# A change to a kernel

A Trainium2 kernel in raw Bass. Each change is traced through the code before it is run; then its result is given, and at the end why.

## The inputs

From the reference program:

~~~python
kernel_name = 'mk_recurrent_d1_jaxref_r2_1e5ea2'
~~~

The reference program's inputs, by name, type and shape:

~~~text
L0_attn_x: float32 [16, 1024, 512]
L0_attn_W_el: float32 [512, 24]
L0_attn_b_el: float32 [24]
L0_attn_W_le: float32 [24, 512]
L0_attn_b_le: float32 [512]
L0_ffn_router_w: float32 [8, 512]
L0_ffn_expert_weights: float32 [8, 512, 512]
~~~

## The kernel

This version passes the check below. Parts that the changes do not touch are left out, as marked.

~~~python
import math
from contextlib import ExitStack
import numpy as np
import concourse.bass as bass
from concourse import mybir
F32 = mybir.dt.float32
F16 = mybir.dt.float16
I32 = mybir.dt.int32
BF16 = mybir.dt.bfloat16
ALU = mybir.AluOpType
ACT = mybir.ActivationFunctionType
AXX = mybir.AxisListType.X
RMAX = bass.bass_isa.ReduceOp.max
P = 128
# ... lines 15 to 17 left out
CS = 16384.0
WS = 16384.0
EPS = 1e-5
INFO_W = 64
GT = 4
U = 4
FAR = 1 << 20
BLOCKS = (2, 4, 8, 16, 32)
def fourier_constants(E):
# ... lines 27 to 31 left out
        for kind in (np.cos, np.sin):
# ... lines 33 to 38 left out
    C = E // P
    table = np.asarray(rows).reshape(C, P, H).transpose(1, 0, 2).reshape(P, C * H)
    ka = np.float32(np.asarray(freq, np.float32) + np.float32(1e-8)).reshape(C, P).T
    w = np.asarray(weight).reshape(C, P).T
    lx = np.log(np.asarray(BLOCKS, np.float64))
# ... lines 44 to 61 stand in the diff
    N = B * S
    T = N // P
    C = E // P
    H = E // 2
    CH = H // P
    Q = H // 2
    TB = U * GT
    R = T // TB
    assert R == NE and Q == P
# ... lines 71 to 77 stand in the diff
    x_tiles = x_rows.rearrange("(t p) e -> p t e", p=P)
    expert_rows = experts.rearrange("e (c p) n -> p e c n", p=P)
    info_dram = nc.dram_tensor("token_info", (N, INFO_W), F32, kind="Internal").ap()
# ... lines 81 to 86 stand in the diff
            return ctx.enter_context(nc.sbuf_tensor(name, shape, dt))
        def sem(name):
            return ctx.enter_context(nc.semaphore(name))
        w_hi = sb("w_hi", [P, NE, C, E], F16)
        w_lo = sb("w_lo", [P, NE, C, E], F16)
# ... lines 92 to 98 stand in the diff
        c_hi = sb("c_hi", [P, CH, H], F16)
        c_lo = sb("c_lo", [P, CH, H], F16)
        wle3 = sb("wle3", [96, E], BF16)
        ident = sb("ident", [P, P])
# ... lines 103 to 110 left out
        unscale = sb("unscale", [P, NE])
        bel = sb("bel", [P, GOLAY_N])
        info = sb("info", [P, TB, INFO_W])
        lat = sb("lat", [P, NL, TB])
        latT = sb("latT", [P, 2, GT * P])
        st6 = sb("st6", [P, TB, 6])
        mv1 = sb("mv1", [P, TB, 2])
        rt1 = sb("rt1", [P, 4, TB])
# ... lines 119 to 125 stand in the diff
        ranks = sb("ranks", [P, NQ, TB])
        slots = sb("slots", [P, NQ, TB])
        used = sb("used", [P, NQ])
        tokf = sb("tokf", [P, TB])
        tok = sb("tok", [P, 2, TB], I32)
# ... lines 131 to 148 stand in the diff
        tab = cst[:, 0:C * H].rearrange("p (c h) -> p c h", c=C)
        o = C * H
        ka, kw = cst[:, o:o + C], cst[:, o + C:o + 2 * C]
        o += 2 * C
        slope_c = cst[:, o:o + len(BLOCKS)]
# ... lines 154 to 165 stand in the diff
        quart = arena[:, 10240:10240 + 2 * CH * E].rearrange("p (s c e) -> p s c e", s=2, c=CH)
        scr = w_hi[:, :, :, :].rearrange("p s c e -> p (s c e)").bitcast(F32)
# ... lines 168 to 179 left out
        wlm = scr[0:96, 7168:7168 + E // 2].bitcast(BF16)
        cqf = scr[:, 7680:7680 + H].rearrange("p (s q) -> p s q", s=2)
# ... lines 182 to 192 stand in the diff
        def two16(t, i):
            return t[:, i:i + E].bitcast(F16).rearrange("p (s e) -> p s e", s=2)
        x2 = xb[:, 0:U * E].rearrange("p (s e) -> p s e", s=U)
        raw2, uv2, o2, ysb2, s2, sg2 = (two(xb, U * E + 2 * E * i) for i in range(6))
        yp2 = raw2[:, :, H:E]
        t2, z2, g2 = (two(arena, 2 * E * i) for i in range(3))
# ... lines 199 to 204 stand in the diff
            v[name] = small[:, at:at + m]
# ... lines 206 to 208 left out
        def sems(names):
            return [sem(x) for x in names.split()]
        ld_x01, ld_cst, ld_small, ld_router = sems("ld_x01 ld_cst ld_small ld_router")
        ld_w = [sem(f"ld_w{i}") for i in range(LH)]
        ld_prep = sem("ld_prep")
        ld_x = [sem(f"ld_x{i}") for i in range(U)]
        dch, pch, d_ready, act_setup, filt_ready = sems("vector_chain pool_chain d_ready act_setup filt_ready")
# ... lines 216 to 219 left out
        norm_ready, norm_red, norm_root, wsc_ready, wpm_ready, whi_ready, wsum_ready, wlo_ready = sems(
            "norm_ready norm_red norm_root wsc_ready wpm_ready whi_ready wsum_ready wlo_ready")
        sort_init, iota_ready = sems("sort_init iota_ready")
        t1_done, t1_copied, mm1_done, latT_copied, back_done, lat_copied = sems(
            "t1_done t1_copied mm1_done latT_copied back_done lat_copied")
        stats_ready, aggr_ready, var_ready, sd_ready, newton, rstd_ready = sems(
            "stats_ready aggr_ready var_ready sd_ready newton rstd_ready")
        route_a, route_c, route_d, dx_ready, exp_ready, corr_ready, bits_copied = sems(
            "route_a route_c route_d dx_ready exp_ready corr_ready bits_copied")
        pairs_ready, rank_mm, slot_ready, scattered, info_ready, info_stored = sems(
            "pairs_ready rank_mm slot_ready scattered info_ready info_stored")
# ... lines 231 to 242 stand in the diff
        TURN = (0, 1, 3, 5)
        block = ctx.enter_context(nc.Block())
        def after(eng, s, v):
            if isinstance(v, int) and v <= 0:
                return
            eng.wait_ge(s, v)
        def rounds(eng, count, step, head=1):
            for i in range(head):
                for k in range(U):
                    step(i, k)
            with eng.Fori(head, count - 1) as i:
                for k in range(U):
# ... lines 255 to 260 stand in the diff
            return not (isinstance(i, int) and i == 0)
        @block.sync
        def _(sp):
            sp.dma_start(x01, x_rows[0:2, :].rearrange("n e -> (n e)").partition_broadcast(P)).then_inc(ld_x01, 16)
            sp.dma_start(cst[:, :], consts).then_inc(ld_cst, 16)
            sp.dma_start(welraw, W_el.rearrange("(c p) n -> p c n", p=P)).then_inc(ld_small, 16)
            sp.dma_start(bel[:, :], b_el.partition_broadcast(P)).then_inc(ld_small, 16)
            sp.wait_ge(zeroed, 1)
            for g in range(3):
                sp.dma_start(wle[32 * g:32 * g + GOLAY_N, :], W_le).then_inc(ld_small, 16)
                sp.dma_start(wle[32 * g + GOLAY_N:32 * g + GOLAY_N + 1, :], b_le.rearrange("(a e) -> a e", a=1)).then_inc(ld_small, 16)
# ... lines 272 to 296 left out
            with sp.Fori(2, R) as i:
# ... lines 298 to 303 stand in the diff
            n = [0]
            def link(ins):
                n[0] += 1
                ins.then_inc(pch, 1)
                pool.wait_ge(pch, n[0])
            G.memset(wle, 0.0).then_inc(zeroed, 1)
            G.memset(wcat[:, :, :], 0.0).then_inc(zeroed, 1)
            G.memset(avg[:, :], 1.0 / E)
            G.memset(ones[:, :], 1.0).then_inc(ones_ready, 1)
# ... lines 313 to 337 left out
            def scatter(i, buf=0):
                pool.wait_ge(slot_ready, i + 1)
                pool.sem_inc(slot_seen, 1)
                for t in range(TB):
                    pool.indirect_dma_start(
                        out=pair_slots, out_offset=bass.IndirectOffsetOnAxis(ap=slot[:, buf, t:t + 1], axis=0),
                        in_=tok[:, buf, t:t + 1], in_offset=None).then_inc(scattered, 16)
# ... lines 345 to 352 left out
            pool.wait_ge(scattered, 16 * T)
# ... lines 354 to 362 stand in the diff
                pool.indirect_dma_start(out=x2[:, k], out_offset=None, in_=x_rows, in_offset=tokens,
                                        bounds_check=N - 1, oob_is_err=False).then_inc(ld_x2[k], 16)
                pool.indirect_dma_start(out=inf2[:, k], out_offset=None, in_=info_dram, in_offset=tokens,
                                        bounds_check=N - 1, oob_is_err=False).then_inc(ld_x2[k], 16)
            def scatter_out(k):
# ... lines 368 to 382 stand in the diff
                scatter_out(k)
# ... lines 384 to 392 stand in the diff
                act.wait_ge(ld_w[e % LH], 16 * (e // LH + 1))
# ... lines 394 to 413 left out
            nc.scalar.activation(msb, psum[:, 2, 0:C * GOLAY_N].rearrange("p (c n) -> p c n", c=C), ACT.Copy,
                                 scale=1.0 / CS).then_inc(m_copied, 1)
# ... lines 416 to 420 left out
            def high(e, scale, buf=0):
                parts = w_hi[:, bass.ds(e, 1)].rearrange("p o c n -> p (o c) n")
                nc.scalar.activation(parts[:, 0:CH], quart[:, buf], ACT.Copy, scale=scale[:, 1:2])
                nc.scalar.activation(parts[:, CH:C], diff[:, bass.ds(e, 1)].rearrange("p o c n -> p (o c) n"), ACT.Copy,
                                     scale=scale[:, 0:1]).then_inc(whi_ready, 1)
# ... lines 426 to 451 left out
            def step1(i, k, last=False):
                ahead = not (last and k + 1 >= U)
                later = later_than_first(i)
                second = isinstance(i, int) and i == 1
# ... lines 456 to 490 left out
            exps(R - 1)
# ... lines 492 to 518 stand in the diff
            def link(ins):
                n[0] += 1
                ins.then_inc(dch, 1)
                dve.wait_ge(dch, n[0])
            def chain(s, base):
                c = [0]
                def link_in(ins, beside=None):
                    c[0] += 1
                    ins.then_inc(s, 1)
                    if beside:
                        beside()
                    dve.wait_ge(s, base + c[0])
                return link_in
# ... lines 532 to 629 left out
            def low_sums(e, scale, buf=0):
                lo, hi = (t[:, bass.ds(e, 1), 0:CH].rearrange("p o c n -> p (o c) n") for t in (w_lo, w_hi))
# ... lines 632 to 651 left out
            def newton_steps(i):
                ve, sd, r0, rt = (rt1[:, c] for c in range(4))
                def first():
# ... lines 655 to 678 left out
            def choose(n, beside=NONE):
                lk = chain(route_a, 12 * n)
# ... lines 681 to 701 left out
                V.tensor_tensor(d2, m2, m1, ALU.subtract).then_inc(dx_ready, 1)
                lk(V.tensor_tensor(eq, l2, each(m2, NE), ALU.is_equal), beside[7])
                lk(V.tensor_tensor(sc, eq, along(ramp, NE), ALU.mult), beside[8])
# ... lines 705 to 739 stand in the diff
                within = psum[:, 6, 0:NQ * TB].rearrange("p (q t) -> p q t", q=NQ)
# ... lines 741 to 784 left out
            rounds(dve, R, step1, head=2)
# ... lines 786 to 866 stand in the diff
            pe.wait_ge(ident_ready, 2)
# ... lines 868 to 918 left out
            def rank(n):
                pe.wait_ge(pairs_ready, n + 1)
                onehot = pairs.rearrange("p q t -> p (q t)")
                mm(psum[:, 6, 0:NQ * TB], nbefore[:, :], onehot, start=True, stop=True)
                mm(psum[:, 7, 0:NQ * TB], ones[:, :], onehot, start=True, stop=True).then_inc(rank_mm, 1)
            def step1(i, k, last=False):
                ahead = not (last and k + 1 >= U)
# ... lines 926 to 937 left out
            for q in range(GT):
# ... lines 939 to 989 stand in the diff
                    if c < 2:
                        ys, fh, fl = yb[:, c * Q:(c + 1) * Q], cq_hi[:, c], cq_lo[:, c]
                    else:
                        ys, fh, fl = yb[:, H:E], c_hi[:, c - 2], c_lo[:, c - 2]
                    mm(ys, hi[:, c], fh, start=False, stop=False)
                    mm(ys, hi[:, c], fl, start=False, stop=False)
# ... lines 996 to 1002 stand in the diff
    import concourse.bacc as bacc
# ... lines 1004 to 1020 left out
~~~

## The check

Each version is built for the chip and then run in the instruction-level simulator with its race detector on. The run must end, and the outputs must be finite and agree with the reference within bounds. A version can fail by a data race, a semaphore race, a deadlock, NaN or inf, wrong values, a read of memory that it has not written, or a refusal by the build. The simulator fills memory that was never written with NaN and refuses most reads of bytes that still belong to an earlier tile.

## Change 1, to the kernel above

~~~diff
--- before.py
+++ after.py
@@ -44,18 +44,25 @@
     n = len(BLOCKS)
     slope = -(n * lx - lx.sum()) / (n * (lx * lx).sum() - lx.sum() ** 2)
     return np.concatenate([table, ka, w, np.broadcast_to(slope, (P, n))], axis=1)
+def pair_path(NE):
+    path = []
+    for head in (0, *range(NE - 1, 1, -1)):
+        path += [(head, b) for b in range(1, NE if head == 0 else head)]
+    return path
 def routing_constants(NE, cap, TB):
-    pairs = [(a, b) for a in range(NE) for b in range(a + 1, NE)]
-    first, second = np.asarray(pairs).T
-    q = np.arange(len(pairs))
+    path = pair_path(NE)
+    head, partner = np.asarray(path).T
+    low, high = np.minimum(head, partner), np.maximum(head, partner)
+    q = np.arange(len(path))
     ramp = NE - np.arange(NE)
-    key = NE * (NE - first) + (NE - second)
+    key = NE * (NE - low) + (NE - high)
     region = q * cap
-    carry = np.tile(np.arange(TB) > 0, len(pairs))
-    tile = np.arange(P)[:, None] + P * np.arange(2)[None, :]
-    not_before = -(np.arange(P)[:, None] >= np.arange(P)[None, :]).astype(np.float64)
-    same = np.concatenate([ramp, key, first, second, region, region // P, carry])
-    return np.concatenate([np.broadcast_to(same, (P, same.size)), tile, not_before], axis=1)
+    carry = np.tile(np.arange(TB) > 0, len(path))
+    lane = np.arange(P)[:, None]
+    own = (lane == q[None, :]).astype(np.float64)
+    not_before = -(lane >= np.arange(P)[None, :]).astype(np.float64)
+    same = np.concatenate([ramp, key, head, partner, region, carry, np.arange(P)])
+    return np.concatenate([np.broadcast_to(same, (P, same.size)), lane, P * lane, own, not_before], axis=1)
 def build(nc, x_in, W_el, b_el, W_le, b_le, router_w, experts, consts, out):
     B, S, E = x_in.shape
     NE = experts.shape[0]
@@ -71,7 +78,12 @@
     NL = NE + GOLAY_N
     LH = 4
     NQ = NE * (NE - 1) // 2
-    NT = -(-(T + NQ - 1) // U) * U
+    PATH = pair_path(NE)
+    NX = NQ
+    NT = NX + T
+    assert NX % U == 0 and T % U == 0 and T == P
+    XR = NX // U
+    MR = NT // U
     TROWS = NQ * T + 2 * P
     x_rows = x_in.rearrange("b s e -> (b s) e")
     out_rows = out.rearrange("b s e -> (b s) e")
@@ -81,6 +93,7 @@
     info_tiles = info_dram.rearrange("(t p) w -> p t w", p=P)
     pair_tokens = nc.dram_tensor("pair_tokens", (TROWS, P), I32, kind="Internal").ap()
     pair_slots = pair_tokens.rearrange("r (c o) -> (r c) o", o=1)
+    extra_dram = nc.dram_tensor("extra_sums", (NX, P, E), F32, kind="Internal").ap()
     ctx = ExitStack()
     with ctx:
         def sb(name, shape, dt=F32):
@@ -92,7 +105,7 @@
         arena = sb("arena", [P, 12288])
         xbuf = sb("xbuf", [P, U, GT, E])
         xT4 = sb("xT4", [P, 2, C, GT * P])
-        CW = NE + 5 * NQ + NQ * TB + 2 + P
+        CW = NE + 4 * NQ + NQ * TB + P + 2 + NQ + P
         cst = sb("cst", [P, C * H + 2 * C + len(BLOCKS) + CW])
         cq_hi = sb("cq_hi", [P, 2, Q], F16)
         cq_lo = sb("cq_lo", [P, 2, Q], F16)
@@ -119,7 +132,7 @@
         rstd = sb("rstd", [P, TB])
         mean4 = sb("mean4", [P, TB])
         rsc = sb("rsc", [P, 8, NE, TB])
-        rsm = sb("rsm", [P, 26, TB])
+        rsm = sb("rsm", [P, 18, TB])
         bits = sb("bits", [P, GOLAY_N, TB])
         fixadd = sb("fixadd", [P, GOLAY_R, TB])
         pairs = sb("pairs", [P, NQ, TB], F16)
@@ -131,18 +144,22 @@
         slot = sb("slot", [P, 2, TB], I32)
         nbefore = sb("nbefore", [P, P], F16)
         ones = sb("ones", [P, P], F16)
-        tq = sb("tq", [P, 3, NQ])
-        tcmp = sb("tcmp", [P, 2, NQ + 1])
-        tone = sb("tone", [P, 2, NQ])
-        tmul = sb("tmul", [P, 2, NQ])
-        tval = sb("tval", [P, 3, 2])
+        tq = sb("tq", [P, 9, NQ])
+        tcmp = sb("tcmp", [P, NQ + 1])
+        tone = sb("tone", [P, NQ])
+        tvals = sb("tvals", [P, 2, 4, NQ])
+        tsel = sb("tsel", [P, 2, 4])
+        tslot = sb("tslot", [P, 1])
+        tend = sb("tend", [P, 1])
         trow = sb("trow", [P, 2], I32)
         tokT = sb("tokT", [P, 2, P], I32)
-        tokTf = sb("tokTf", [P, 2, P])
-        tile_tok = sb("tile_tok", [P, 2 * P], I32)
-        tile_exp = sb("tile_exp", [1, 2, 2 * P], I32)
+        tdiag = sb("tdiag", [P, 2, P], F16)
+        tile_tok = sb("tile_tok", [P, NT], I32)
+        tile_exp = sb("tile_exp", [1, 3, P], I32)
         gidx = sb("gidx", [P, U], I32)
         sidx = sb("sidx", [P, U], I32)
+        ctmp = sb("ctmp", [P, 2, 2, NE])
+        cab = sb("cab", [P, U, 2])
         small = sb("small", [P, 256])
         inf2 = sb("inf2", [P, U, INFO_W])
         psum = ctx.enter_context(nc.psum_tensor("banks", [P, 8, 512], F32))
@@ -154,12 +171,15 @@
         o += len(BLOCKS)
         ramp = cst[:, o:o + NE]
         o += NE
-        key_c, first_c, second_c, region_c, row_c = (cst[:, o + NQ * i:o + NQ * (i + 1)] for i in range(5))
-        o += 5 * NQ
+        key_c, first_c, second_c, region_c = (cst[:, o + NQ * i:o + NQ * (i + 1)] for i in range(4))
+        o += 4 * NQ
         carry_c = cst[:, o:o + NQ * TB]
         o += NQ * TB
-        tile_c = cst[:, o:o + 2]
-        nbefore_c = cst[:, o + 2:o + 2 + P]
+        iota_c = cst[:, o:o + P]
+        o += P
+        lane_c, base_c, own_c = cst[:, o:o + 1], cst[:, o + 1:o + 2], cst[:, o + 2:o + 2 + NQ]
+        o += 2 + NQ
+        nbefore_c = cst[:, o:o + P]
         raw = arena[:, 0:8192].rearrange("p (s c e) -> p s c e", s=LH, c=C)
         diff = arena[:, 0:NE * CH * E].rearrange("p (s c e) -> p s c e", s=NE, c=CH)
         prep = arena[:, 8192:8192 + C * E].rearrange("p (c e) -> p c e", c=C)
@@ -182,11 +202,15 @@
         xb = xbuf[:, :, :, :].rearrange("p u t e -> p (u t e)")
         lg = lat[:, 0:NE]
         eq, sc, oh1, oh2, l2, ex, dl, ux = (rsc[:, i] for i in range(8))
-        (m1, m2, mx1, mx2, zs, d2, e2, p1, p2, den, w1, w2, u1, u2, nlow, nhigh, fix, kmax, kmin, isa, isb,
-         wa1, wa2, wb1, wb2, slotf) = (rsm[:, i] for i in range(26))
+        (m1, m2, mx1, mx2, zs, d2, e2, p1, p2, den, w1, w2, nlow, nhigh, fix, kmax, kmin,
+         slotf) = (rsm[:, i] for i in range(18))
         oh12, ux12 = rsc[:, 2:4], rsc[:, 6:8]
-        p12, w12, u12, isab, wa12 = (rsm[:, i:i + 2] for i in (7, 10, 12, 19, 21))
+        p12, w12 = (rsm[:, i:i + 2] for i in (7, 10))
         far = xT4[:, :, :, :].rearrange("p b c n -> p (b c n)").bitcast(I32)[:, 0:TROWS]
+        tokTf = latT[:, 0, 0:2 * P].rearrange("p (h t) -> p h t", h=2)
+        to_tile = latT[:, 1, 0:2 * NT].rearrange("p (h t) -> p h t", h=2)
+        onehot = xT4[:, :, :, :].rearrange("p b c n -> p (b c n)")[:, 0:T * 2 * NE].rearrange(
+            "p (t s e) -> p t s e", s=2, e=NE)
         info_bits = info[:, :, 16:64].bitcast(BF16).rearrange("p t (g c) -> p t g c", g=3)
         def two(t, i):
             return t[:, i:i + 2 * E].rearrange("p (s e) -> p s e", s=2)
@@ -199,6 +223,8 @@
         hi2, lo2 = (two16(arena, 6 * E + E * i) for i in range(2))
         hl2 = arena[:, 8 * E:10 * E].bitcast(F16).rearrange("p (s v c e) -> p s v c e", s=2, v=2, c=C)
         bT2 = arena[0:96, 10 * E:10 * E + P].bitcast(BF16).rearrange("p (s e) -> p s e", s=2)
+        acc2 = two(arena, 11 * E)
+        ebuf = arena[:, 13 * E:(13 + U) * E].rearrange("p (s e) -> p s e", s=U)
         v, at = {}, 0
         for name, m in (("st", 12), ("mv", 4), ("ve", 2), ("sd", 2), ("r0", 2), ("rt", 2), ("mu", 5), ("cnt", 5), ("ly", 5),
                         ("D", 1), ("wD", 1), ("a", 1), ("b", 1), ("arg", C), ("ph", C), ("s1", C), ("q1", C), ("q2", C)):
@@ -231,12 +257,15 @@
         slot_seen, latT_seen, o_seen = sems("slot_seen latT_seen o_seen")
         prep_seen = sem("prep_seen")
         wdiff_ready, wadd_ready = sems("wdiff_ready wadd_ready")
-        rows_ready, rows_loaded, rows_float, rows_turned, exps_mm, tiles_ready = sems(
-            "rows_ready rows_loaded rows_float rows_turned exps_mm tiles_ready")
+        rows_ready, rows_loaded, rows_float, exps_mm, toks_mm, diag_ready, spread_mm, tiles_ready = sems(
+            "rows_ready rows_loaded rows_float exps_mm toks_mm diag_ready spread_mm tiles_ready")
         ld_x2 = [sem(f"ld_x2_{i}") for i in range(U)]
+        ld_e = [sem(f"ld_e{i}") for i in range(U)]
         stored = [sem(f"stored{i}") for i in range(2)]
+        extra_stored = [sem(f"extra_stored{i}") for i in range(2)]
         inf_init, gidx_ready, sidx_ready, raw_ready, uv_ready, hi_ready, split_ready = sems(
             "inf_init gidx_ready sidx_ready raw_ready uv_ready hi_ready split_ready")
+        coef_mul, coef_sum, coef_ready, x_done, x_scaled, acc_ready = sems("coef_mul coef_sum coef_ready x_done x_scaled acc_ready")
         uvT_done, hl_ready, e_done, t_ready, z_ready, g_ready, y_done, y_copied, s_ready, sg_ready, o_ready = sems(
             "uvT_done hl_ready e_done t_ready z_ready g_ready y_done y_copied s_ready sg_ready o_ready")
         yp_ready = sem("yp_ready")
@@ -255,6 +284,16 @@
                     step(i, k)
             for k in range(U):
                 step(count - 1, k, last=True)
+        def main_rounds(eng, step):
+            for k in range(U):
+                step(XR, k)
+            with eng.Fori(XR + 1, MR - 1) as i:
+                for k in range(U):
+                    step(i, k)
+            for k in range(U):
+                step(MR - 1, k, last=True)
+        def first_main(i):
+            return isinstance(i, int) and i == XR
         def at(i, k, ahead):
             return i + (k + ahead) // U, (k + ahead) % U
         def later_than_first(i):
@@ -298,6 +337,19 @@
                 for k in range(U):
                     load(i, k)
                 load_expert(i)
+            for n in range(NX):
+                sp.wait_ge(acc_ready, n + 1)
+                sp.dma_start(extra_dram[n], acc2[:, n % 2]).then_inc(extra_stored[n % 2], 16)
+            sp.wait_ge(tiles_ready, 3)
+            for b in range(2):
+                sp.wait_ge(extra_stored[b], 16 * (NX // 2))
+            def extra_sum(i, k, last=False):
+                m = (i - XR) * U + k
+                if not first_main(i):
+                    sp.wait_ge(t_ready, m - U + 1)
+                which = sp.value_load(tile_exp[0:1, 2, bass.ds(m, 1)], min_val=0, max_val=NX - 1)
+                sp.dma_start(ebuf[:, k], extra_dram[bass.ds(which, 1)].rearrange("o p e -> p (o e)")).then_inc(ld_e[k], 16)
+            main_rounds(sp, extra_sum)
         @block.gpsimd
         def _(pool):
             G = nc.gpsimd
@@ -354,9 +406,7 @@
             pool.wait_ge(rows_ready, 1)
             for h in range(2):
                 pool.indirect_dma_start(out=tokT[:, h], out_offset=None, in_=pair_tokens,
-                                        in_offset=bass.IndirectOffsetOnAxis(ap=trow[:, h:h + 1], axis=0)).then_inc(rows_loaded, 16)
-            G.memset(inf2[:, :, :], 0.0).then_inc(inf_init, 1)
-            pool.wait_ge(inf_init, 1)
+                                        in_offset=bass.IndirectOffsetOnAxis(ap=trow[:, h:h + 1], axis=1)).then_inc(rows_loaded, 16)
             pool.wait_ge(info_stored, 16 * R)
             def gather(k):
                 tokens = bass.IndirectOffsetOnAxis(ap=gidx[:, k:k + 1], axis=0)
@@ -368,15 +418,39 @@
                 pool.indirect_dma_start(out=out_rows, out_offset=bass.IndirectOffsetOnAxis(ap=sidx[:, k:k + 1], axis=0),
                                         in_=o2[:, k % 2], in_offset=None,
                                         bounds_check=N - 1, oob_is_err=False).then_inc(stored[k % 2], 16)
+            def extra_coef(n):
+                k = n % U
+                pool.wait_ge(ld_x2[k], 32 * (n // U + 1))
+                after(pool, x_scaled, n - U + 1)
+                c = 8 + PATH[n][1]
+                G.tensor_tensor(cab[:, k, 0:1], inf2[:, k, c:c + 1], tq[:, 7, n:n + 1], ALU.mult).then_inc(coef_ready, 1)
+            def main_coef(i, k):
+                m = (i - XR) * U + k
+                pool.wait_ge(ld_x2[k], 32 * (i + 1))
+                if not (first_main(i) and k < 2):
+                    pool.wait_ge(coef_sum, m - 1)
+                G.tensor_tensor(ctmp[:, k % 2], onehot[:, bass.ds(m, 1)].rearrange("p o s e -> p (o s) e"),
+                                inf2[:, k, 8:8 + NE].unsqueeze(1).broadcast_to([P, 2, NE]), ALU.mult).then_inc(coef_mul, 1)
+            def extra_step(n):
+                if n + 2 < NX:
+                    extra_coef(n + 2)
+                else:
+                    main_coef(*at(n // U, n % U, 2))
+                pool.wait_ge(gidx_ready, n + U + 1)
+                pool.wait_ge(uvT_done, n + 1)
+                gather(n % U)
             def step(i, k, last=False):
-                j, b = i * U + k, k % 2
-                pool.wait_ge(sg_ready, j + 1)
-                after(pool, stored[b], 16 * (i * (U // 2) + k // 2))
+                m, j, b = (i - XR) * U + k, i * U + k, k % 2
+                if not (last and k + 2 >= U):
+                    main_coef(*at(i, k, 2))
+                pool.wait_ge(sg_ready, m + 1)
+                if not (first_main(i) and k < 2):
+                    pool.wait_ge(stored[b], 16 * ((i - XR) * (U // 2) + k // 2))
                 G.tensor_tensor(o2[:, b], sg2[:, b], x2[:, k], ALU.add).then_inc(o_ready, 1)
-                pool.wait_ge(sidx_ready, j + 1)
+                pool.wait_ge(sidx_ready, m + 1)
                 if not last:
                     pool.wait_ge(gidx_ready, j + U + 1)
-                pool.wait_ge(o_ready, j + 1)
+                pool.wait_ge(o_ready, m + 1)
                 pool.sem_inc(o_seen, 1)
                 if not last:
                     gather(k)
@@ -384,9 +458,14 @@
             for k in range(U):
                 pool.wait_ge(gidx_ready, k + 1)
                 gather(k)
-            rounds(pool, NT // U, step)
+            pool.wait_ge(tiles_ready, 3)
+            extra_coef(0)
+            extra_coef(1)
+            for n in range(NX):
+                extra_step(n)
+            main_rounds(pool, step)
             for b in range(2):
-                pool.wait_ge(stored[b], 16 * (NT // 2))
+                pool.wait_ge(stored[b], 16 * (T // 2))
         @block.scalar
         def _(act):
             def norm(e):
@@ -492,27 +571,47 @@
             bits_copy(R - 1)
             info_store(R - 1)
             def front(i, k):
-                j, b = i * U + k, k % 2
-                act.wait_ge(uvT_done, j + 1)
-                after(act, y_done, j - 1)
+                n, b = i * U + k, k % 2
+                act.wait_ge(uvT_done, n + 1)
+                if isinstance(i, int) and n < NX + 2:
+                    after(act, x_done, n - 1)
+                else:
+                    act.wait_ge(y_done, (i - XR) * U + k - 1)
                 nc.scalar.activation(hl2[:, b], psum[:, 0].bitcast(F16).rearrange("p (v c n) -> p v c n", v=2, c=C), ACT.Copy)
                 nc.scalar.activation(bT2[:, b], psum[0:96, 1, 0:P // 2].bitcast(BF16), ACT.Copy).then_inc(hl_ready, 1)
+            def high_part(i, k):
+                n, b = i * U + k, k % 2
+                act.wait_ge(uv_ready, n + 1)
+                after(act, uvT_done, n - 1)
+                nc.scalar.activation(hi2[:, b], uv2[:, b], ACT.Copy, scale=inf2[:, k, 1:2]).then_inc(hi_ready, 1)
+            def extra_step(n):
+                k, b = n % U, n % 2
+                act.wait_ge(x_done, n + 1)
+                act.wait_ge(coef_ready, n + 1)
+                after(act, acc_ready, n - 1)
+                nc.scalar.activation(t2[:, b], psum[:, 4 + k], ACT.Copy, scale=cab[:, k, 0:1]).then_inc(x_scaled, 1)
+                front(*at(n // U, k, 1))
+                high_part(*at(n // U, k, 2))
             def step(i, k, last=False):
-                j, b = i * U + k, k % 2
-                act.wait_ge(e_done, 2 * j + 1)
-                after(act, z_ready, j - 1)
-                nc.scalar.activation(t2[:, b], psum[:, 4 + b], ACT.Identity, scale=inf2[:, k, 3:4],
-                                     bias=inf2[:, k, 2:3]).then_inc(t_ready, 1)
+                m, b = (i - XR) * U + k, k % 2
                 if not (last and k + 1 >= U):
                     front(*at(i, k, 1))
-                act.wait_ge(z_ready, j + 1)
-                after(act, sg_ready, j - 1)
-                nc.scalar.activation(g2[:, b], z2[:, b], ACT.Silu).then_inc(g_ready, 1)
-                act.wait_ge(y_done, j + 1)
-                after(act, s_ready, j - 1)
+                if not (last and k + 2 >= U):
+                    high_part(*at(i, k, 2))
+                act.wait_ge(z_ready, m + 1)
+                if not (first_main(i) and k < 2):
+                    act.wait_ge(sg_ready, m - 1)
+                nc.scalar.activation(g2[:, b], z2[:, b], ACT.Silu, bias=inf2[:, k, 2:3]).then_inc(g_ready, 1)
+                act.wait_ge(y_done, m + 1)
+                if not (first_main(i) and k < 2):
+                    act.wait_ge(s_ready, m - 1)
                 nc.scalar.activation(ysb2[:, b, Q:E], psum[:, 2 + b, Q:E], ACT.Copy, scale=1.0 / (XS * CS)).then_inc(y_copied, 1)
+            high_part(0, 0)
+            high_part(0, 1)
             front(0, 0)
-            rounds(act, NT // U, step)
+            for n in range(NX):
+                extra_step(n)
+            main_rounds(act, step)
         @block.vector
         def _(dve):
             n = [0]
@@ -705,35 +804,28 @@
                 lk(V.tensor_reduce(mx2, over(sc), AXX, ALU.max), beside[9])
                 V.tensor_tensor(oh2, sc, each(mx2, NE), ALU.is_equal)
                 V.tensor_tensor(kmin, mx1, mx2, ALU.min)
-                V.tensor_tensor(isa, mx1, mx2, ALU.is_gt)
                 lk(V.tensor_tensor(kmax, mx1, mx2, ALU.max), beside[10])
-                V.tensor_scalar(isb, isa, -1.0, 1.0, ALU.mult, ALU.add)
                 lk(V.scalar_tensor_tensor(kmax, kmax, float(NE), kmin, ALU.mult, ALU.add), beside[11])
                 V.tensor_tensor(pairs[:, :, :], each(kmax, NQ), along(key_c, NQ), ALU.is_equal).then_inc(pairs_ready, 1)
             def weigh(n, beside=NONE):
-                lk = chain(route_c, 9 * n)
+                lk = chain(route_c, 7 * n)
                 dve.wait_ge(exp_ready, n + 1)
                 V.tensor_reduce(zs, over(ex), AXX, ALU.add)
                 after(dve, info_stored, 16 * n)
                 V.tensor_copy(info[:, :, 0], mean4[:, :])
                 V.tensor_scalar(info[:, :, 1], rstd[:, :], XS, None, ALU.mult)
-                lk(V.tensor_tensor(ux12, oh12, unscale[:, :].unsqueeze(1).unsqueeze(3).broadcast_to([P, 2, NE, TB]), ALU.mult),
-                   beside[0])
-                V.tensor_reduce(u12, ux12.rearrange("p s n t -> p s t n"), AXX, ALU.add)
-                lk(V.reciprocal(p1, zs), beside[1])
-                lk(V.tensor_tensor(p2, e2, p1, ALU.mult), beside[2])
-                lk(V.tensor_tensor(den, p1, p2, ALU.add), beside[3])
-                lk(V.tensor_scalar(den, den, 1e-6, None, ALU.add), beside[4])
-                lk(V.reciprocal(den, den))
+                V.tensor_tensor(ux12, oh12, unscale[:, :].unsqueeze(1).unsqueeze(3).broadcast_to([P, 2, NE, TB]), ALU.mult)
+                lk(V.reciprocal(p1, zs), beside[0])
+                lk(V.tensor_tensor(p2, e2, p1, ALU.mult), beside[1])
+                lk(V.tensor_tensor(den, p1, p2, ALU.add), beside[2])
+                lk(V.tensor_scalar(den, den, 1e-6, None, ALU.add), beside[3])
+                lk(V.reciprocal(den, den), beside[4])
                 lk(V.tensor_tensor(w12, p12, each(den, 2), ALU.mult))
                 V.tensor_tensor(p12, p12, w12, ALU.mult)
-                lk(V.tensor_tensor(u12, u12, w12, ALU.mult))
+                lk(V.tensor_tensor(ux12, ux12, w12.unsqueeze(2).broadcast_to([P, 2, NE, TB]), ALU.mult))
                 V.tensor_tensor(info[:, :, 2], p1, p2, ALU.add)
-                V.tensor_tensor(wb1, isb, u1, ALU.mult)
-                V.tensor_tensor(wb2, isa, u2, ALU.mult)
-                lk(V.tensor_tensor(wa12, isab, u12, ALU.mult))
-                V.tensor_tensor(info[:, :, 3], wa12[:, 0], wa12[:, 1], ALU.add)
-                V.tensor_tensor(info[:, :, 4], wb1, wb2, ALU.add).then_inc(info_ready, 1)
+                V.tensor_tensor(info[:, :, 8:8 + NE].rearrange("p t e -> p e t"), ux12[:, 0], ux12[:, 1],
+                                ALU.add).then_inc(info_ready, 1)
             def place(n, buf=0, beside=NONE):
                 lk = chain(route_d, 5 * n)
                 totals = psum[:, 7, 0:NQ * TB].rearrange("p (q t) -> p q t", q=NQ)
@@ -786,81 +878,152 @@
             choose(R - 1)
             place(R - 1, 1)
             weigh(R - 1)
-            count, tiles, end = (tq[:, c] for c in range(3))
+            count, end, start, tile_of, base, within, before, live, again = (tq[:, c] for c in range(9))
             dve.wait_ge(slot_ready, R)
-            V.memset(tmul[:, 0], 1.0)
-            V.memset(tcmp[:, :, NQ:NQ + 1], 0.0)
+            V.memset(tvals[:, 0, 0], 1.0)
+            V.memset(tcmp[:, NQ:NQ + 1], 0.0)
+            V.memset(before, 0.0)
+            V.memset(again[:, 0:1], 0.0)
+            V.memset(acc2[:, 1], 0.0)
             link(V.tensor_tensor(count, used[:, :], region_c, ALU.subtract))
-            link(V.tensor_scalar(tiles, count, 1.0 / P, (P - 1) / (2.0 * P), ALU.mult, ALU.add))
-            link(V.tensor_scalar(tiles, tiles, 8388608.0, None, ALU.add))
-            link(V.tensor_scalar(tiles, tiles, 8388608.0, None, ALU.subtract))
-            link(V.tensor_tensor_scan(end, tmul[:, 0], tiles, 0.0, ALU.mult, ALU.add))
-            link(V.tensor_tensor(end, end, tiles, ALU.subtract))
-            V.tensor_tensor(count, row_c, end, ALU.subtract)
-            link(V.tensor_tensor(tcmp[:, :, 0:NQ], tile_c.unsqueeze(2).broadcast_to([P, 2, NQ]),
-                                 end.unsqueeze(1).broadcast_to([P, 2, NQ]), ALU.is_ge))
-            link(V.tensor_tensor(tone[:, :, :], tcmp[:, :, 0:NQ], tcmp[:, :, 1:NQ + 1], ALU.subtract))
-            for c, values in enumerate((first_c, second_c, count)):
-                link(V.tensor_tensor(tmul[:, :, :], tone[:, :, :], values.unsqueeze(1).broadcast_to([P, 2, NQ]), ALU.mult))
-                link(V.tensor_reduce(tval[:, c], tmul[:, :, :], AXX, ALU.add))
-            V.tensor_tensor(trow[:, :], tval[:, 2], tile_c, ALU.add).then_inc(rows_ready, 1)
+            link(V.tensor_tensor_scan(end, tvals[:, 0, 0], count, 0.0, ALU.mult, ALU.add))
+            link(V.tensor_tensor(start, end, count, ALU.subtract))
+            V.tensor_scalar(tcmp[:, 0:NQ], start, base_c, None, ALU.is_le)
+            link(V.tensor_scalar(tile_of, start, 1.0 / P, -(P - 1) / (2.0 * P), ALU.mult, ALU.add))
+            V.tensor_tensor(tone[:, :], tcmp[:, 0:NQ], tcmp[:, 1:NQ + 1], ALU.subtract)
+            link(V.tensor_scalar(tile_of, tile_of, 8388608.0, None, ALU.add))
+            V.tensor_tensor(tvals[:, 0, 0], region_c, start, ALU.subtract)
+            link(V.tensor_scalar(tile_of, tile_of, 8388608.0, None, ALU.subtract))
+            V.tensor_copy(tvals[:, 0, 1], end)
+            link(V.tensor_scalar(base, tile_of, float(P), None, ALU.mult))
+            V.tensor_copy(tvals[:, 0, 2], first_c)
+            V.tensor_copy(tvals[:, 0, 3], second_c)
+            V.tensor_tensor(tvals[:, 1, 2], end, base, ALU.subtract)
+            link(V.tensor_tensor(within, start, base, ALU.subtract))
+            V.tensor_tensor(tvals[:, 1, 0], region_c, within, ALU.subtract)
+            V.tensor_copy(tvals[:, 1, 1], within)
+            V.tensor_copy(tvals[:, 1, 3], tile_of)
+            link(V.scalar_tensor_tensor(tvals[:, 1, 2], within, 0.0, tvals[:, 1, 2], ALU.is_gt, ALU.mult))
+            V.tensor_tensor(tvals[:, 0], tvals[:, 0], tone[:, :].unsqueeze(1).broadcast_to([P, 4, NQ]), ALU.mult)
+            link(V.tensor_tensor(tvals[:, 1], tvals[:, 1], own_c.unsqueeze(1).broadcast_to([P, 4, NQ]), ALU.mult))
+            link(V.tensor_reduce(tsel[:, :, :], tvals[:, :, :, :], AXX, ALU.add))
+            V.tensor_tensor(trow[:, 0:1], tsel[:, 0, 0:1], base_c, ALU.add)
+            V.tensor_copy(trow[:, 1:2], tsel[:, 1, 0:1]).then_inc(rows_ready, 1)
+            low = 0
+            high = NE - 1
+            for head in range(NE - 1, 1, -1):
+                V.tensor_copy(before[:, high:high + head - 1], end[:, low:low + head - 1])
+                low, high = high, high + head - 1
+            V.tensor_tensor(again[:, 1:NQ], tile_of[:, 1:NQ], tile_of[:, 0:NQ - 1], ALU.is_equal)
+            V.tensor_scalar(to_tile[:, 0, 0:NX], tile_of, lane_c, None, ALU.is_equal)
+            V.tensor_scalar(to_tile[:, 1, 0:NX], tile_of, tsel[:, 1, 3:4], None, ALU.is_equal)
+            V.tensor_copy(to_tile[:, 0, NX:NT], ident[:, :])
+            V.tensor_scalar(to_tile[:, 1, NX:NT], iota_c, tsel[:, 1, 3:4], None, ALU.is_equal)
+            V.tensor_tensor(tend[:, :], tsel[:, 0, 1:2], base_c, ALU.subtract)
+            V.tensor_scalar(tdiag[:, 0], ident[:, :], tsel[:, 0, 2:3], None, ALU.mult)
+            link(V.tensor_scalar(tdiag[:, 1], ident[:, :], tsel[:, 0, 3:4], None, ALU.mult))
+            V.tensor_tensor(live, before, base, ALU.is_le)
+            link(V.tensor_tensor(count, to_tile[:, 0, 0:NX], iota_c[:, 0:NX], ALU.mult))
+            V.tensor_reduce(tslot[:, :], count, AXX, ALU.max).then_inc(diag_ready, 1)
+            link(V.scalar_tensor_tensor(live, within, 0.0, live, ALU.is_gt, ALU.mult))
             for e in range(NE):
                 low_differences(e)
             dve.wait_ge(exps_mm, 1)
-            V.tensor_copy(tile_exp[:, :, :], psum[0:1, 1, 0:4 * P].rearrange("o (v t) -> o v t", v=2)).then_inc(tiles_ready, 1)
+            V.tensor_copy(tile_exp[:, :, :], psum[0:1, 1, 0:3 * P].rearrange("o (v t) -> o v t", v=3)).then_inc(tiles_ready, 1)
+            dve.wait_ge(spread_mm, 1)
+            V.tensor_tensor(onehot, psum[:, 3, 0:2 * P].rearrange("p (s t) -> p t s", s=2).unsqueeze(3).broadcast_to([P, T, 2, NE]),
+                            iota_c[:, 0:NE].unsqueeze(1).unsqueeze(1).broadcast_to([P, T, 2, NE]),
+                            ALU.is_equal).then_inc(tiles_ready, 1)
             dve.wait_ge(rows_loaded, 32)
-            V.tensor_copy(tokTf[:, :, :], tokT[:, :, :]).then_inc(rows_float, 1)
-            dve.wait_ge(rows_turned, 1)
-            V.tensor_copy(tile_tok[:, :], psum[:, 0, 0:2 * P]).then_inc(tiles_ready, 1)
+            link(V.tensor_copy(tokTf[:, :, :], tokT[:, :, :]))
+            V.scalar_tensor_tensor(tokTf[:, 0], iota_c, tend[:, 0:1], tokTf[:, 0], ALU.is_lt, ALU.mult)
+            link(V.scalar_tensor_tensor(tokTf[:, 1], iota_c, tsel[:, 1, 2:3], tokTf[:, 1], ALU.is_lt, ALU.mult))
+            V.scalar_tensor_tensor(tokTf[:, 1], iota_c, tsel[:, 1, 1:2], tokTf[:, 1], ALU.is_ge, ALU.mult).then_inc(rows_float, 1)
+            dve.wait_ge(toks_mm, 1)
+            V.tensor_copy(tile_tok[:, :], psum[:, 5, 0:NT]).then_inc(tiles_ready, 1)
             def gidx_copy(i, k):
                 V.tensor_copy(gidx[:, k:k + 1], tile_tok[:, bass.ds(i * U + k, 1)]).then_inc(gidx_ready, 1)
-            def split(i, k):
-                j, b = i * U + k, k % 2
+            def halves_of(i, k):
+                n, b = i * U + k, k % 2
                 dve.wait_ge(ld_x2[k], 32 * (i + 1))
+                after(dve, hi_ready, n - 1)
                 V.tensor_tensor(raw2[:, b, 0:H], x2[:, k, 0:H], x2[:, k, H:E], ALU.add).then_inc(raw_ready, 1)
                 V.tensor_tensor(uv2[:, b, H:E], x2[:, k, 0:H], x2[:, k, H:E], ALU.subtract)
-                dve.wait_ge(raw_ready, j + 1)
+                dve.wait_ge(raw_ready, n + 1)
                 V.scalar_tensor_tensor(uv2[:, b, 0:Q], raw2[:, b, 0:Q], inf2[:, k, 0:1], raw2[:, b, Q:H], ALU.subtract, ALU.add)
                 V.tensor_tensor(uv2[:, b, Q:H], raw2[:, b, 0:Q], raw2[:, b, Q:H], ALU.subtract).then_inc(uv_ready, 1)
-                dve.wait_ge(uv_ready, j + 1)
-                after(dve, uvT_done, j - 1)
-                V.tensor_scalar(hi2[:, b], uv2[:, b], inf2[:, k, 1:2], None, ALU.mult).then_inc(hi_ready, 1)
-                dve.wait_ge(hi_ready, j + 1)
+            def low_part(i, k):
+                n, b = i * U + k, k % 2
+                dve.wait_ge(hi_ready, n + 1)
+                after(dve, uvT_done, n - 1)
                 V.scalar_tensor_tensor(lo2[:, b], uv2[:, b], inf2[:, k, 1:2], hi2[:, b], ALU.mult,
                                        ALU.subtract).then_inc(split_ready, 1)
+            def main_coef(i, k):
+                m = (i - XR) * U + k
+                dve.wait_ge(coef_mul, m + 1)
+                if first_main(i):
+                    dve.wait_ge(x_scaled, NX - U + k + 1)
+                V.tensor_reduce(cab[:, k], ctmp[:, k % 2], AXX, ALU.add).then_inc(coef_sum, 1)
+            def extra_step(n):
+                b = n % 2
+                halves_of(*at(n // U, n % U, 2))
+                dve.wait_ge(x_scaled, n + 1)
+                after(dve, extra_stored[b], 16 * (n // 2))
+                after(dve, acc_ready, n)
+                V.scalar_tensor_tensor(acc2[:, b], acc2[:, 1 - b], again[:, n:n + 1], t2[:, b], ALU.mult,
+                                       ALU.add).then_inc(acc_ready, 1)
+                gidx_copy(n // U + 1, n % U)
+                low_part(*at(n // U, n % U, 2))
+                if n + 2 >= NX:
+                    main_coef(*at(n // U, n % U, 2))
             def step(i, k, last=False):
-                j, b = i * U + k, k % 2
-                dve.wait_ge(t_ready, j + 1)
-                after(dve, g_ready, j - 1)
-                dve.wait_ge(e_done, 2 * j + 2)
-                V.scalar_tensor_tensor(z2[:, b], psum[:, 6 + b], inf2[:, k, 4:5], t2[:, b], ALU.mult,
-                                       ALU.add).then_inc(z_ready, 1)
-                if not (last and k + 2 >= U):
-                    split(*at(i, k, 2))
+                m, b = (i - XR) * U + k, k % 2
+                dve.wait_ge(ld_e[k], 16 * (i - XR + 1))
+                dve.wait_ge(coef_sum, m + 1)
+                dve.wait_ge(e_done, 2 * m + 1)
+                V.scalar_tensor_tensor(t2[:, b], psum[:, 4 + b], cab[:, k, 0:1], ebuf[:, k], ALU.mult,
+                                       ALU.add).then_inc(t_ready, 1)
+                ahead = not (last and k + 2 >= U)
+                if ahead:
+                    halves_of(*at(i, k, 2))
                 if not last:
                     gidx_copy(i + 1, k)
-                if later_than_first(i):
-                    dve.wait_ge(stored[b], 16 * ((i - 1) * (U // 2) + k // 2 + 1))
-                dve.wait_ge(y_copied, j + 1)
+                dve.wait_ge(e_done, 2 * m + 2)
+                if not (first_main(i) and k < 2):
+                    dve.wait_ge(g_ready, m - 1)
+                dve.wait_ge(t_ready, m + 1)
+                V.scalar_tensor_tensor(z2[:, b], psum[:, 6 + b], cab[:, k, 1:2], t2[:, b], ALU.mult,
+                                       ALU.add).then_inc(z_ready, 1)
+                if ahead:
+                    low_part(*at(i, k, 2))
+                    main_coef(*at(i, k, 2))
+                if not first_main(i):
+                    dve.wait_ge(stored[b], 16 * ((i - XR - 1) * (U // 2) + k // 2 + 1))
+                dve.wait_ge(y_copied, m + 1)
                 for part, sign in enumerate((ALU.add, ALU.subtract)):
                     ins = V.scalar_tensor_tensor(yp2[:, b, part * Q:(part + 1) * Q], psum[:, 2 + b, 0:Q], 1.0 / (XS * CS),
                                                  ysb2[:, b, Q:H], ALU.mult, sign)
                 ins.then_inc(yp_ready, 1)
-                dve.wait_ge(yp_ready, j + 1)
+                dve.wait_ge(yp_ready, m + 1)
                 for part, sign in enumerate((ALU.add, ALU.subtract)):
                     ins = V.tensor_tensor(s2[:, b, part * H:(part + 1) * H], yp2[:, b, 0:H], ysb2[:, b, H:E], sign)
                 ins.then_inc(s_ready, 1)
-                V.tensor_copy(sidx[:, k:k + 1], tile_tok[:, bass.ds(j, 1)]).then_inc(sidx_ready, 1)
-                after(dve, o_ready, j - 1)
-                dve.wait_ge(g_ready, j + 1)
-                dve.wait_ge(s_ready, j + 1)
+                V.tensor_copy(sidx[:, k:k + 1], tile_tok[:, bass.ds(i * U + k, 1)]).then_inc(sidx_ready, 1)
+                if not (first_main(i) and k < 2):
+                    dve.wait_ge(o_ready, m - 1)
+                dve.wait_ge(g_ready, m + 1)
+                dve.wait_ge(s_ready, m + 1)
                 V.tensor_tensor(sg2[:, b], s2[:, b], g2[:, b], ALU.mult).then_inc(sg_ready, 1)
-            dve.wait_ge(tiles_ready, 2)
+            dve.wait_ge(tiles_ready, 3)
             for k in range(U):
                 gidx_copy(0, k)
-            split(0, 0)
-            split(0, 1)
-            rounds(dve, NT // U, step)
+            halves_of(0, 0)
+            low_part(0, 0)
+            halves_of(0, 1)
+            low_part(0, 1)
+            for n in range(NX):
+                extra_step(n)
+            main_rounds(dve, step)
         @block.tensor
         def _(pe):
             mm = nc.tensor.matmul
@@ -939,51 +1102,64 @@
                 turn(0, 0, q)
             rounds(pe, R, step1)
             rank(R - 1)
-            pe.wait_ge(rows_ready, 1)
+            pe.wait_ge(diag_ready, 1)
             pe.wait_ge(t1_copied, T)
-            for c in range(2):
-                for h in range(2):
-                    last = mm(psum[0:1, 1, (2 * c + h) * P:(2 * c + h + 1) * P], tval[:, c, h:h + 1], ident[:, :],
-                              start=True, stop=True)
+            for v_, col in enumerate((tsel[:, 0, 2:3], tsel[:, 0, 3:4], tslot[:, 0:1])):
+                last = mm(psum[0:1, 1, v_ * P:(v_ + 1) * P], col, ident[:, :], start=True, stop=True)
             last.then_inc(exps_mm, 1)
+            mm(psum[:, 3, 0:2 * P], ones[:, :], tdiag[:, :, :].rearrange("p s t -> p (s t)"), start=True,
+               stop=True).then_inc(spread_mm, 1)
             pe.wait_ge(rows_float, 1)
             for h in range(2):
-                last = nc.tensor.transpose(psum[:, 0, h * P:(h + 1) * P], tokTf[:, h], ident[:, :])
-            last.then_inc(rows_turned, 1)
-            pe.wait_ge(tiles_ready, 2)
+                last = mm(psum[:, 5, 0:NT], tokTf[:, h], to_tile[:, h], start=(h == 0), stop=(h == 1))
+            last.then_inc(toks_mm, 1)
+            pe.wait_ge(tiles_ready, 3)
             pe.wait_ge(wsum_ready, NE)
             pe.wait_ge(wlo_ready, NE)
             def front(i, k):
-                j, b = i * U + k, k % 2
-                pe.wait_ge(split_ready, j + 1)
-                after(pe, hl_ready, j)
+                n, b = i * U + k, k % 2
+                pe.wait_ge(split_ready, n + 1)
+                after(pe, hl_ready, n)
                 nc.tensor.transpose(psum[0:96, 1, 0:P // 2].bitcast(BF16), inf2[:, k, 16:64].bitcast(BF16), ident_b[:, :])
                 turned = psum[:, 0].bitcast(F16).rearrange("p (v c n) -> p v c n", v=2, c=C)
                 for v_, part in enumerate((hi2, lo2)):
                     for c in range(C):
                         last = nc.tensor.transpose(turned[:, v_, c], part[:, b, c * P:(c + 1) * P], ident_h[:, :])
                 last.then_inc(uvT_done, 1)
+            def expert(ps, b, e):
+                hi, lo = hl2[:, b, 0], hl2[:, b, 1]
+                for c in range(C):
+                    wh = w_hi[:, bass.ds(e, 1), c].rearrange("p o n -> p (o n)")
+                    wl = w_lo[:, bass.ds(e, 1), c].rearrange("p o n -> p (o n)")
+                    mm(ps, hi[:, c], wh, start=(c == 0), stop=False)
+                    mm(ps, hi[:, c], wl, start=False, stop=False)
+                    end = mm(ps, lo[:, c], wh, start=False, stop=(c == C - 1))
+                return end
+            def extra_step(n):
+                k, b = n % U, n % 2
+                after(pe, x_scaled, n - U + 1)
+                pe.wait_ge(hl_ready, n + 1)
+                expert(psum[:, 4 + k], b, PATH[n][1]).then_inc(x_done, 1)
+                front(*at(n // U, k, 1))
             def step(i, k, last=False):
-                j, b = i * U + k, k % 2
-                which = [pe.value_load(tile_exp[0:1, c, bass.ds(j, 1)], min_val=0, max_val=NE - 1) for c in range(2)]
+                m, b = (i - XR) * U + k, k % 2
+                which = [pe.value_load(tile_exp[0:1, c, bass.ds(m, 1)], min_val=0, max_val=NE - 1) for c in range(2)]
                 hi, lo = hl2[:, b, 0], hl2[:, b, 1]
-                def expert(c_, e):
-                    ps = psum[:, 4 + 2 * c_ + b]
-                    for c in range(C):
-                        wh = w_hi[:, bass.ds(e, 1), c].rearrange("p o n -> p (o n)")
-                        wl = w_lo[:, bass.ds(e, 1), c].rearrange("p o n -> p (o n)")
-                        mm(ps, hi[:, c], wh, start=(c == 0), stop=False)
-                        mm(ps, hi[:, c], wl, start=False, stop=False)
-                        end = mm(ps, lo[:, c], wh, start=False, stop=(c == C - 1))
-                    end.then_inc(e_done, 1)
-                after(pe, t_ready, j - 1)
-                pe.wait_ge(hl_ready, j + 1)
-                expert(0, which[0])
+                if first_main(i) and k < 2:
+                    pe.wait_ge(x_scaled, NX - U + k + 1)
+                else:
+                    pe.wait_ge(t_ready, m - 1)
+                pe.wait_ge(hl_ready, i * U + k + 1)
+                expert(psum[:, 4 + b], b, which[0]).then_inc(e_done, 1)
                 if not (last and k + 1 >= U):
                     front(*at(i, k, 1))
-                after(pe, z_ready, j - 1)
-                expert(1, which[1])
-                after(pe, s_ready, j - 1)
+                if first_main(i) and k < 2:
+                    pe.wait_ge(x_scaled, NX - U + k + 3)
+                else:
+                    pe.wait_ge(z_ready, m - 1)
+                expert(psum[:, 6 + b], b, which[1]).then_inc(e_done, 1)
+                if not (first_main(i) and k < 2):
+                    pe.wait_ge(s_ready, m - 1)
                 yb = psum[:, 2 + b]
                 mm(yb, bT2[:, b], wle3[:, :], start=True, stop=False)
                 for c in range(C):
@@ -996,7 +1172,9 @@
                     end = mm(ys, lo[:, c], fh, start=False, stop=(c == C - 1))
                 end.then_inc(y_done, 1)
             front(0, 0)
-            rounds(pe, NT // U, step)
+            for n in range(NX):
+                extra_step(n)
+            main_rounds(pe, step)
 _INS = ["L0_attn_x", "L0_attn_W_el", "L0_attn_b_el", "L0_attn_W_le", "L0_attn_b_le", "L0_ffn_router_w",
         "L0_ffn_expert_weights"]
 def kernel(**inputs):
~~~

### Trace

1. The diff, in order.
- Constants: `pair_path` reorders the pairs. `routing_constants` now gives ramp, key, head, partner, region, carry, iota, lane, base, own and not_before.
- Sizes: `NX = NQ`, `NT = NX + T`, with XR and MR. New DRAM `extra_dram`.
- SBUF: `rsm` shrinks. The `tq`, `tvals`, `tsel`, `tdiag`, `ctmp` and `cab` tiles are new or resized. `tokTf` and `to_tile` alias latT, and `onehot` aliases xT4. `acc2` and `ebuf` alias the arena.
- Semaphores: ld_e, extra_stored, coef_*, x_done, x_scaled, acc_ready, toks_mm, diag_ready, spread_mm.
- sync: stores the extra sums and loads `ebuf`.
- Pool: token gather on axis 1, the inf2 memset removed, coefficients and two phases added.
- ACT: hi2 moves here, and t2 is scaled in the extra phase.
- DVE: new routing weights, tile tables and accumulation.
- PE: tile tables on banks 1, 3, 5. Extra experts use banks 4 to 7.

2. Numbers. `assert R == NE and Q == P` with Q = E/4 gives E = 512, H = 256, C = 4, CH = 2. T = 128 gives R = 128/16 = 8, so NE = 8. NQ = 28, NT = 156, XR = 7, MR = 39. The assertions hold. The path has 7 + 6 + 5 + 4 + 3 + 2 + 1 = 28 entries. CW is 8 + 112 + 448 + 128 + 2 + 28 + 128, which matches the concatenated columns.

3. Aliases outside the arena. `onehot` needs 128·16 = 2048 columns, and xT4 has 4096. `to_tile` needs 312 and `tokTf` 256, and a latT half has 512. `psum[:, 5, 0:NT]` is 156 columns, within one bank.

4. Is inf2 ever unwritten now? Masked token entries become 0 through `ALU.mult`, so no gather names FAR. Every gather row is in bounds and inf2 is wholly written. Losing the memset is harmless.

5. Extra handshakes. At n = 0, PE fills bank 4 and raises x_done to 1. ACT waits x_done 1 and coef_ready 1, then writes t2[0]. DVE waits x_scaled 1 and raises acc_ready to 1. At n = 4, PE waits x_scaled 1 before reusing bank 4. At n = 2, ACT waits acc_ready 1 before rewriting t2[0], and DVE waits extra_stored[0] at 16. At n = 27 the store needs acc_ready 28. In the first main step, PE waits x_scaled 25 for bank 4 and 27 for bank 6, the last users being n = 24 and 26. These counts agree.

6. Main handshakes. For m = 0, `coef_sum` 1 comes from DVE at extra n = 26, after Pool raised coef_mul to 1 in its own n = 26. The sync queue waits tiles_ready 3 and extra_stored 16·14 on both buffers before loading ebuf. A later load into ebuf[k] waits t_ready m − U + 1, after its reader. At m = 127 no further gather is awaited. No cycle appears.

7. Rounding of `tile_of`. Start 0 gives −0.49609. Adding 8388608 gives 8388607.504, below 2^23, where fp32 spacing is 0.5, so the result is 8388607.5. Subtraction leaves −0.5, not 0. Then base[0] = −64 and within[0] = 64, so `trow[0, 1]` = −64. Does that spoil values? Lane 0's second fragment keeps iota 64 and up, which are valid slots 0 onward. It matches only extra column 0, since iota never equals −0.5. `live[0]` tests 0 <= −64 and is 0, so the coefficient is 0. Main tile 0 uses `tcmp` on start and is right. The arithmetic tolerates the error, but the gather is handed an offset of −64, which names a place 64 elements before `pair_tokens`. How the simulator treats that offset is not printed, so an out-of-bounds refusal remains possible.

8. Arena overlap. `diff = arena[:, 0:NE * CH * E]` spans columns 0 to 8192, 1024 per expert. `acc2 = two(arena, 11 * E)` spans 5632 to 6656, and acc2[:, 1] is 6144 to 6656. That is the first half of diff for expert 6 (6144 to 7168), one 512-column c-chunk. Who writes it, and when? DVE runs `V.memset(acc2[:, 1], 0.0)` right after `slot_ready` R, before the pair tables.

9. Is diff still live then? Further down the same DVE queue stands `for e in range(NE): low_differences(e)`. Its body is left out. However, `high` on ACT builds w_hi's upper half from `diff`, and `low_sums` handles only `0:CH`, so the low parts of CH:C are left to `low_differences`, with diff the printed source of that half. Nothing between reloads columns 6144 to 6656.

10. Effect at e = 6. The high chunk holds fp16(scale·d). A low part formed as scaled diff minus high would see 0 and give −high, so the sum of high and low cancels for 128 contraction rows. Tokens routed to expert 6 lose one c-chunk of the difference half. The arena writes to hi2 and hl2 come behind `low_differences` through uv_ready or split_ready; this memset comes ahead. Everything stays finite.

11. Is the memset also a race against ACT's `high(6)`? The whi_ready waits are in left-out lines. A DVE `low_sums(6)` needs w_hi from the same `high` call, which would order it. This stays a lesser possibility.

12. Weighing. The memset over live expert 6 differences is met on every schedule and yields finite wrong outputs. The −64 gather offset is also certain, but its contents are masked, so it matters only if the simulator refuses the address. The forecast is wrong values, with an out-of-bounds stop as the main alternative.

Verdict before the run: it gives wrong values (chance of passing: 10 in 100).

### Result

The version failed with a data race.

~~~text
RaceCondition: Single-core race (core 0)
READ(rsm) without proper synchronization with prior op WRITE(rsm) which is DVE instruction #193, but this READ is only synchronized with DVE instructions through #190.
Prior Instruction I-2461 : DVE TensorReduce wait:S[exp_ready]>=1 out=[dt.float32@rsm_set+64:[[288, 128], [1, 16]]] in=[dt.float32@rsc_set+640:[[1024, 128], [1, 16], [16, 8]]] op=AluOpType.add axis=AxisListType.X 
Current Instruction I-2465 : DVE Reciprocal out=[dt.float32@rsm_set+112:[[288, 128], [1, 16]]] in=[dt.float32@rsm_set+64:[[288, 128], [1, 16]]]  update:S[route_c]++1
~~~

## Why change 1 failed

Another version passed the same check. Against the failing version (the hunks that bear on the fault; 4 others are left out):

~~~diff
--- before.py
+++ after.py
@@ -808,18 +808,19 @@
                 lk(V.scalar_tensor_tensor(kmax, kmax, float(NE), kmin, ALU.mult, ALU.add), beside[11])
                 V.tensor_tensor(pairs[:, :, :], each(kmax, NQ), along(key_c, NQ), ALU.is_equal).then_inc(pairs_ready, 1)
             def weigh(n, beside=NONE):
-                lk = chain(route_c, 7 * n)
+                lk = chain(route_c, 8 * n)
                 dve.wait_ge(exp_ready, n + 1)
                 V.tensor_reduce(zs, over(ex), AXX, ALU.add)
                 after(dve, info_stored, 16 * n)
                 V.tensor_copy(info[:, :, 0], mean4[:, :])
                 V.tensor_scalar(info[:, :, 1], rstd[:, :], XS, None, ALU.mult)
-                V.tensor_tensor(ux12, oh12, unscale[:, :].unsqueeze(1).unsqueeze(3).broadcast_to([P, 2, NE, TB]), ALU.mult)
-                lk(V.reciprocal(p1, zs), beside[0])
-                lk(V.tensor_tensor(p2, e2, p1, ALU.mult), beside[1])
-                lk(V.tensor_tensor(den, p1, p2, ALU.add), beside[2])
-                lk(V.tensor_scalar(den, den, 1e-6, None, ALU.add), beside[3])
-                lk(V.reciprocal(den, den), beside[4])
+                lk(V.tensor_tensor(ux12, oh12, unscale[:, :].unsqueeze(1).unsqueeze(3).broadcast_to([P, 2, NE, TB]), ALU.mult),
+                   beside[0])
+                lk(V.reciprocal(p1, zs), beside[1])
+                lk(V.tensor_tensor(p2, e2, p1, ALU.mult), beside[2])
+                lk(V.tensor_tensor(den, p1, p2, ALU.add), beside[3])
+                lk(V.tensor_scalar(den, den, 1e-6, None, ALU.add), beside[4])
+                lk(V.reciprocal(den, den))
                 lk(V.tensor_tensor(w12, p12, each(den, 2), ALU.mult))
                 V.tensor_tensor(p12, p12, w12, ALU.mult)
                 lk(V.tensor_tensor(ux12, ux12, w12.unsqueeze(2).broadcast_to([P, 2, NE, TB]), ALU.mult))
~~~

The race is on `zs` in `weigh`. `V.tensor_reduce(zs, over(ex), AXX, ALU.add)` (I-2461) increments nothing. The change stripped the `lk` from the `ux12` product, so `lk(V.reciprocal(p1, zs), beside[0])` (I-2465) reads `zs` with no wait after its write. Between them stand only two writes to `info` and the unlinked `ux12` product. The pair is that of n = 0 (`exp_ready` >= 1), for which `after(dve, info_stored, 16 * n)` emits no wait; for later n that wait is on the info store, not on these instructions. The message agrees: the write is DVE #193, and the read is synchronized only through #190.

The message fits this rule of the check: a DVE read after a DVE write needs a wait on an increment that covers the write, or an explicit drain. Before the change, the `lk` on `ux12` came after the reduce, and its wait covered both.

The repair restores `lk(V.tensor_tensor(ux12, ...), beside[0])`, shifts the `beside` slots and sets `chain(route_c, 8 * n)` for eight links. That orders the pair, so it is a cure.

For a chip, the Trainium skill's VectorE page says DRAIN does not make a same-engine read-after-write safe, but it also measured that one intervening DVE op removes the staleness. Three stand here, so harm is unclear.

The trace in hindsight. No step visited `weigh`; step 1 reduced it to "new routing weights". The dropped `lk` was never examined. Listing the waits that went with it would have shown `zs` written by an unlinked reduce and read by the next linked instruction. `weigh` runs before the tail, so this race is met before anything in steps 7 to 10.

Steps 8 to 10 found a likely second fault: `acc2[:, 1]` at columns 6144 to 6656 lies over `diff` of expert 6, ahead of `low_differences`. Step 12 called it met on every schedule with wrong outputs, which is more than the print supports, since the body of `low_differences` is left out. No run shows its effect.

Step 7's arithmetic is right: 8388607.5 and then −0.5, giving a `trow` entry of −64. A constant of 12582912.0 would keep the sum where fp32 spacing is 1. Step 7 left `within` as tolerable and an out-of-bounds refusal of the gather as possible; whether the −64 gather is refused was not run.

To carry over. When an edit removes a link or wait from one instruction in a chain on VectorE, list every earlier unlinked write that the same wait covered, and check each one's next reader, here `zs`.
